# Embedding lookups, pairwise bilinear field interactions and a three-layer ReLU MLP

A Trainium2 kernel in raw Bass, and a series of changes to it. Each change is traced through the code, then its result is given.

Four hot units of two fields are picked by one-hot matmuls on three bf16 parts of their tables, and the other sixteen are gathered by Pool into six `gathered` slots, transposed by PE or DVE and saved into `x` by ACT. PE then walks 49 rounds of up to four duos: `interact` writes a bilinear product into one of three `y_ps` slots, DVE multiplies it by the partner fields into one of sixteen `prod` slots, and two rounds later `sum_round` reduces the products into `z_ps` with selector matmuls. In rounds 25 to 47 Pool first adds the two high-half products onto the low-half ones. ACT saves each block of eight rounds into `zT`, and PE runs the three dense layers with ACT doing the ReLUs. Counting semaphores such as `y_ready`, `prod_ready`, `added`, `summed` and `x_ready` order the engines.

## The inputs

The reference program's inputs, by name, type and shape:

~~~text
dense_ctx: float32 [512, 16]
ids: int32 [512, 40]
tbl_0: float32 [125000, 64]
tbl_1: float32 [12500, 64]
tbl_2: float32 [1000, 64]
tbl_3: float32 [1000, 64]
tbl_4: float32 [1000, 64]
tbl_5: float32 [125000, 64]
tbl_6: float32 [1250, 64]
tbl_7: float32 [12500, 64]
tbl_8: float32 [1250, 64]
tbl_9: float32 [12500, 64]
tbl_10: float32 [12500, 64]
tbl_11: float32 [125000, 64]
tbl_12: float32 [1000, 64]
tbl_13: float32 [12500, 64]
tbl_14: float32 [1250, 64]
tbl_15: float32 [12500, 64]
tbl_16: float32 [1250, 64]
tbl_17: float32 [1000, 64]
tbl_18: float32 [1250, 64]
tbl_19: float32 [1250, 64]
tbl_20: float32 [1250, 64]
tbl_21: float32 [1250, 64]
tbl_22: float32 [1250, 64]
tbl_23: float32 [1250, 64]
tbl_24: float32 [1000, 64]
tbl_25: float32 [1250, 64]
tbl_26: float32 [12500, 64]
tbl_27: float32 [1000, 64]
tbl_28: float32 [1000, 64]
tbl_29: float32 [1000, 64]
tbl_30: float32 [1250, 64]
tbl_31: float32 [1250, 64]
tbl_32: float32 [1000, 64]
tbl_33: float32 [1000, 64]
tbl_34: float32 [1000, 64]
tbl_35: float32 [1000, 64]
tbl_36: float32 [1000, 64]
tbl_37: float32 [1000, 64]
tbl_38: float32 [1250, 64]
tbl_39: float32 [1250, 64]
W_top1: float32 [796, 512]
b_top1: float32 [512]
W_top2: float32 [512, 256]
b_top2: float32 [256]
W_top3: float32 [256, 1]
L0_rec_W: float32 [780, 64, 64]
~~~

## The kernel

This version passes the check below.

~~~python
from contextlib import ExitStack
import concourse.bass as bass
from concourse import mybir
F32 = mybir.dt.float32
I32 = mybir.dt.int32
I16 = mybir.dt.int16
BF16 = mybir.dt.bfloat16
ALU = mybir.AluOpType
ACT = mybir.ActivationFunctionType
ROWS = 128
BANK = 512
FIELDS = 40
DIM = 64
BATCH = 512
DENSE = 16
CHUNKS = BATCH // ROWS
UNITS = FIELDS // 2
QUAD = 32
ROUND = 4
DUO_SLOTS = 3
PROD_ROUNDS = 4
PROD_SLOTS = PROD_ROUNDS * ROUND
LAG = 2
GATHER_SLOTS = 6
W_SLOTS = 8
PAIRED = 14
QUADS = (UNITS - PAIRED) // 2
BLOCK_ROUNDS = QUAD // 4
GATHER_LEAD = 8
FOLDED = range(11, 18)
GATHERED_FIRST = 24
def pair_index(i, j):
    return i * FIELDS - i * (i + 1) // 2 + (j - i - 1)
HOT_FIELDS = [2, 3, 4, 12, 17, 24, 27, 28]
HOT_UNITS = len(HOT_FIELDS) // 2
LANES = 128
WARM_UP = 8
PARTS = 3
FIELD_ORDER = HOT_FIELDS + [f for f in range(FIELDS) if f not in HOT_FIELDS]
def fields_of(u):
    return FIELD_ORDER[2 * u], FIELD_ORDER[2 * u + 1]
class Plan:
    def __init__(self):
        pairs = []
        for u in range(PAIRED):
            pairs += [("pair", k, u) for k in range(u - u % 2)]
            if u % 4 == 3:
                pairs += self.mixed(u)
        full = len(pairs) // ROUND
        self.rounds = [pairs[i * ROUND:(i + 1) * ROUND] for i in range(full)]
        self.quad_start = []
        inside = pairs[full * ROUND:]
        for c in range(QUADS):
            u = PAIRED + 2 * c
            self.quad_start.append(len(self.rounds))
            if u % 4 == 2:
                inside += self.mixed(u + 1)
            if len(inside) == ROUND:
                self.rounds.append(inside)
                inside = []
            for k in range(0, u, 2):
                self.rounds.append([("low", k, c), ("low", k + 1, c), ("high", k, c), ("high", k + 1, c)])
        if inside:
            self.rounds.append(inside)
        assert all(len(r) == ROUND for r in self.rounds[:-1])
        self.duos = [d for r in self.rounds for d in r]
        self.blocks = -(-len(self.rounds) // BLOCK_ROUNDS)
        assert len(self.rounds) == BLOCK_ROUNDS * (self.blocks - 1) + 1 and ROUND * 4 + DENSE == QUAD
        self.gather_after = self.gather_times()
        self.added = []
        for r in range(self.quad_start[0] + 2, len(self.rounds)):
            if self.is_quad(r) and self.gather_after[-1] <= ROUND * (r + 1):
                self.added.append(r)
    def gather_times(self):
        parts = 2 * CHUNKS
        after = [0] * GATHERED_FIRST + list(range(1, parts * (UNITS - HOT_UNITS) - GATHERED_FIRST + 1))
        for u in range(HOT_UNITS + GATHERED_FIRST // parts, UNITS):
            assert after[parts * (u + 1 - HOT_UNITS) - 1] + GATHER_LEAD <= self.transposed_at(u)
        for u in range(HOT_UNITS + GATHER_SLOTS, UNITS):
            assert after[parts * (u - HOT_UNITS)] > self.transposed_at(u - GATHER_SLOTS)
        return after
    def mixed(self, u):
        return [(f"mix{n}", u - 3, u) for n in range(3)]
    def by_pe(self, u):
        return len([v for v in range(HOT_UNITS, u + 1) if v not in FOLDED])
    def is_quad(self, r):
        return self.rounds[r][0][0] == "low"
    def first_round(self, u):
        if u >= PAIRED:
            return self.quad_start[(u - PAIRED) // 2]
        return next(d for d, duo in enumerate(self.duos) if u in duo[1:]) // ROUND
    def transposed_at(self, u):
        if u <= HOT_UNITS:
            return 0
        if u >= FOLDED.start:
            gathered = 2 * CHUNKS * (u + 1 - HOT_UNITS) - GATHERED_FIRST + GATHER_LEAD
            return max(ROUND * -(-gathered // ROUND), self.transposed_at(u - 1) // ROUND * ROUND + ROUND)
        return next(d for d, duo in enumerate(self.duos) if u in duo[1:])
    def tile_pairs(self, d, half):
        kind, k, c = self.duos[d]
        if kind.startswith("mix"):
            row, columns = self.mixture(kind, k)[half]
            return tuple((fields_of(row)[half], fields_of(unit)[field], slice(0, DIM)) for unit, field in columns)
        i = fields_of(k)[half]
        if kind == "pair":
            return tuple((i, j, slice(0, DIM)) for j in fields_of(c))
        part = slice(0, DIM // 2) if kind == "low" else slice(DIM // 2, DIM)
        u = PAIRED + 2 * c
        return tuple((i, j, part) for j in fields_of(u) + fields_of(u + 1))
    def mixture(self, kind, k):
        m = k + 2
        return {
            "mix0": ((k, ((k + 1, 0), (k + 1, 1))), (m, ((m + 1, 0), (m + 1, 1)))),
            "mix1": ((m, ((m, 1), (m + 1, 1))), (k, ((k, 0), (k + 1, 0)))),
            "mix2": ((m + 1, ((m, 0), (m + 1, 1))), (k + 1, ((k, 1), (k + 1, 0)))),
        }[kind]
    def place(self, d, half):
        r, n = divmod(d, ROUND)
        row = 4 * (r % BLOCK_ROUNDS)
        if not self.is_quad(r):
            row += 2 * (n // 2)
        return r // BLOCK_ROUNDS, 2 * (n % 2) + half, row
def dlrm_tower(nc, ids, hot_ids, lane_rows, tables, w1_in, w2_in, head_in, dense_in, w_in, identity, selector, out):
    plan = Plan()
    NBLK = plan.blocks
    H1 = w1_in.shape[2]
    H2 = w2_in.shape[2]
    M1, M2 = H1 // ROWS, H2 // ROWS
    with ExitStack() as ctx:
        def sb(name, shape, dt=F32):
            return ctx.enter_context(nc.sbuf_tensor(name, shape, dt))
        def psum(name, shape):
            return ctx.enter_context(nc.psum_tensor(name, shape, F32))
        def sem(name):
            return ctx.enter_context(nc.semaphore(name))
        ids_sb = sb("ids_sb", [ROWS, CHUNKS, FIELDS], I32)
        ident = sb("ident", [ROWS, ROWS])
        select = sb("select", [ROWS, 2, 2 * QUAD])
        per_lane = lane_rows.shape[1]
        lane_rows_sb = sb("lane_rows_sb", [LANES, per_lane])
        gathered = sb("gathered", [ROWS, GATHER_SLOTS, CHUNKS, 2 * DIM])
        x = sb("x", [ROWS, UNITS, BATCH])
        x_mix = sb("x_mix", [ROWS, 4, BATCH])
        x_quad = sb("x_quad", [ROWS, 2 * QUADS, BATCH])
        x_fold = sb("x_fold", [ROWS, 2, CHUNKS, 2 * DIM])
        w = sb("w", [ROWS, W_SLOTS, ROUND, ROWS])
        prod = sb("prod", [ROWS, PROD_SLOTS, 2, BATCH])
        zT = sb("zT", [ROWS, NBLK, BATCH])
        last_z = sb("last_z", [ROWS, BATCH])
        zeros = last_z[:, :].bitcast(BF16)
        w1 = sb("w1", [ROWS, NBLK, H1])
        w2 = sb("w2", [ROWS, M1, H2])
        head = sb("head", [ROWS, M1 + M2 + M2 * QUAD])
        y_out = sb("y_out", [ROWS, BATCH // 4])
        hot = [prod[:, n // 2, n % 2, :].bitcast(BF16) for n in range(PROD_SLOTS)]
        hot += [x[:, u, :].bitcast(BF16) for u in range(HOT_UNITS, UNITS)]
        hot_tables = [prod[:, PROD_SLOTS - 1 - u, :, :] for u in range(HOT_UNITS)]
        hot_ids_sb = [prod[:, PROD_SLOTS - 1 - HOT_UNITS - u // 2, u % 2, :].bitcast(I16) for u in range(HOT_UNITS)]
        hot_rest = [x_quad[:, 2 * u:2 * u + 2, :] for u in range(QUADS)] + [zT[:, 0:2, :]]
        hot_last = [zT[:, 2 + u, :].bitcast(BF16) for u in range(HOT_UNITS)]
        assert HOT_UNITS * per_lane <= len(hot) and HOT_UNITS <= len(hot_rest) and 2 + HOT_UNITS < NBLK
        h1 = [prod[:, m // 2, m % 2, :] for m in range(M1)]
        h2 = [prod[:, M1 // 2 + m // 2, m % 2, :] for m in range(M2)]
        batch_halves = [slice(0, BATCH // 2), slice(BATCH // 2, BATCH)]
        b1, b2, w3 = head[:, 0:M1], head[:, M1:M1 + M2], head[:, M1 + M2:]
        y_ps = psum("y_ps", [ROWS, DUO_SLOTS, 2, BANK])
        z_ps = psum("z_ps", [ROWS, BANK])
        t_ps = psum("t_ps", [ROWS, BANK])
        hot_ps = [y_ps[:, 2, 0, :], y_ps[:, 2, 1, :], y_ps[:, 1, 0, :], t_ps[:, :]][4 - HOT_UNITS:]
        h1_ps = [t_ps[:, :], y_ps[:, 0, 0, :], y_ps[:, 0, 1, :], y_ps[:, 1, 0, :]]
        h2_ps = [[y_ps[:, 1, 1, :], y_ps[:, 2, 0, :]], h1_ps[0:2]]
        out_ps = y_ps[:, 2, 1, 0:BATCH // 4]
        first_ps = z_ps
        assert M1 == len(h1_ps) and M2 == len(h2_ps[0])
        ids_loaded = sem("ids_loaded")
        ident_loaded = sem("ident_loaded")
        select_loaded = sem("select_loaded")
        head_loaded = sem("head_loaded")
        w1_loaded = sem("w1_loaded")
        dense_loaded = sem("dense_loaded")
        first_half_loaded = sem("first_half_loaded")
        lane_rows_loaded = sem("lane_rows_loaded")
        hot_ids_loaded = [sem(f"hot_ids_loaded{u}") for u in range(HOT_UNITS)]
        hot_tables_loaded = [sem(f"hot_tables_loaded{u}") for u in range(HOT_UNITS)]
        zeros_ready = sem("zeros_ready")
        hot_ready = sem("hot_ready")
        rest_ready = sem("rest_ready")
        last_ready = sem("last_ready")
        hot_picked = sem("hot_picked")
        w_loaded = [sem(f"w_loaded{s}") for s in range(W_SLOTS)]
        unit_gathered = [sem(f"unit_gathered{s}") for s in range(GATHER_SLOTS)]
        unit_transposed = sem("unit_transposed")
        unit_folded = sem("unit_folded")
        x_ready = sem("x_ready")
        quad_ready = sem("quad_ready")
        mix_ready = sem("mix_ready")
        y_ready = sem("y_ready")
        prod_ready = sem("prod_ready")
        added = sem("added")
        summed = sem("summed")
        z_saved = sem("z_saved")
        last_copied = sem("last_copied")
        h1_summed = sem("h1_summed")
        h1_ready = sem("h1_ready")
        h2_summed = sem("h2_summed")
        h2_ready = sem("h2_ready")
        out_summed = sem("out_summed")
        out_ready = sem("out_ready")
        out_stored = sem("out_stored")
        block = ctx.enter_context(nc.Block())
        def upper(numbers):
            return numbers.bitcast(BF16)[:, :, 1::2]
        def copy_last(engine, m):
            for q in range(4):
                at = m * QUAD + ROUND * q
                engine.dma_start(zT[at:at + ROUND, NBLK - 1, :],
                                 last_z[q * QUAD:q * QUAD + ROUND, :]).then_inc(last_copied, 16)
        @block.sync
        def _(sp):
            for u in range(HOT_UNITS):
                sp.dma_start(hot_ids_sb[u],
                             hot_ids[u:u + 1, :].broadcast_to([LANES, 2 * BATCH])).then_inc(hot_ids_loaded[u], 16)
                if u == 0:
                    sp.wait_ge(hot_ids_loaded[0], 16)
            sp.dma_start(ident[:, :], identity).then_inc(ident_loaded, 16)
            for r in range(len(plan.rounds)):
                slot = r % W_SLOTS
                if r == 2:
                    sp.wait_ge(x_ready, 1)
                if r >= W_SLOTS:
                    sp.wait_ge(y_ready, ROUND * (r - W_SLOTS + 1))
                duos = len(plan.rounds[r])
                sp.dma_start(w[:, slot, 0:duos, :],
                             w_in[:, ROUND * r:ROUND * r + duos, :]).then_inc(w_loaded[slot], 16)
            sp.wait_ge(z_saved, NBLK)
            for m in range(M1 // 2):
                copy_last(sp, m)
            sp.wait_ge(out_ready, 1)
            sp.dma_start(out.rearrange("(q b) o -> q (b o)", q=4), y_out[0:ROWS:QUAD, :]).then_inc(out_stored, 16)
            sp.wait_ge(out_stored, 16)
        @block.gpsimd
        def _(pool):
            pool.wait_ge(ids_loaded, 16)
            def gather(g):
                u, part = divmod(g, 2 * CHUNKS)
                s, c = divmod(part, CHUNKS)
                f = fields_of(u)[s]
                slot = u % GATHER_SLOTS
                if part == 0 and u >= HOT_UNITS + GATHER_SLOTS:
                    pool.wait_ge(x_ready, u - GATHER_SLOTS + 1)
                nc.gpsimd.indirect_dma_start(
                    gathered[:, slot, c, s * DIM:(s + 1) * DIM], None, tables[f][:, :],
                    bass.IndirectOffsetOnAxis(ap=ids_sb[:, c, f:f + 1], axis=0),
                ).then_inc(unit_gathered[slot], 16)
            for g in range(2 * CHUNKS * HOT_UNITS, 2 * CHUNKS * UNITS):
                gather(g)
            for r in plan.added:
                for n in range(2):
                    low = (ROUND * r + n) % PROD_SLOTS
                    high = low + 2
                    pool.wait_ge(prod_ready, ROUND * r + n + 3)
                    nc.gpsimd.tensor_tensor(prod[:, low, :, :], prod[:, low, :, :], prod[:, high, :, :],
                                            ALU.add).then_inc(added, 1)
        @block.scalar
        def _(act):
            act.dma_start(lane_rows_sb[:, :], lane_rows).then_inc(lane_rows_loaded, 16)
            act.dma_start(ids_sb[:, :, :], ids).then_inc(ids_loaded, 16)
            half = per_lane // 2 * DIM
            for s, f in enumerate(fields_of(0)):
                act.dma_start(hot_tables[0][:, s, :half], tables[f][:, :half]).then_inc(first_half_loaded, 16)
            for s, f in enumerate(fields_of(0)):
                act.dma_start(hot_tables[0][:, s, half:], tables[f][:, half:]).then_inc(hot_tables_loaded[0], 16)
            act.wait_ge(hot_ids_loaded[0], 16)
            for u in range(1, HOT_UNITS):
                for s, f in enumerate(fields_of(u)):
                    act.dma_start(hot_tables[u][:, s, :], tables[f]).then_inc(hot_tables_loaded[u], 16)
            act.dma_start(select[:, :, :], selector).then_inc(select_loaded, 16)
            act.dma_start(head[:, :], head_in).then_inc(head_loaded, 16)
            for m in range(M1):
                act.dma_start(zT[(m + 1) * QUAD - DENSE:(m + 1) * QUAD, NBLK - 1, :],
                              dense_in).then_inc(dense_loaded, 16)
            def save_x(u):
                if u < HOT_UNITS:
                    act.wait_ge(hot_picked, u + 1)
                    nc.scalar.copy(x[:, u, :], hot_ps[u]).then_inc(x_ready, 1)
                elif u not in FOLDED:
                    act.wait_ge(unit_transposed, plan.by_pe(u))
                    bank = first_ps if u == HOT_UNITS else t_ps
                    nc.scalar.copy(x[:, u, :], bank[:, :]).then_inc(x_ready, 1)
                else:
                    act.wait_ge(unit_folded, u - FOLDED.start + 1)
                    for e in range(ROWS // QUAD):
                        for b in range(ROWS // QUAD):
                            to = x[e * QUAD:(e + 1) * QUAD, u, :].rearrange("e (c b) -> e c b", c=CHUNKS)
                            last = nc.scalar.copy(to[:, :, b * QUAD:(b + 1) * QUAD],
                                                  x_fold[b * QUAD:(b + 1) * QUAD, u % 2, :, e * QUAD:(e + 1) * QUAD])
                    last.then_inc(x_ready, 1)
                if u >= PAIRED:
                    act.wait_ge(x_ready, u + 1)
                    for s in range(2):
                        for h in range(2):
                            n = 2 * (u % 2) + s
                            last = nc.scalar.copy(x_quad[n * QUAD:(n + 1) * QUAD, u - PAIRED - u % 2 + h, :],
                                                  x[s * DIM + h * QUAD:s * DIM + (h + 1) * QUAD, u, :])
                    last.then_inc(quad_ready, 1)
            def save_mixture(k):
                if k:
                    before = next(d for d, duo in enumerate(plan.duos) if duo[0] == "mix2" and duo[1] == k - 4)
                    act.wait_ge(prod_ready, before + 1)
                act.wait_ge(x_ready, k + 4)
                for n, kind in enumerate(("mix1", "mix2")):
                    for half, (_, columns) in enumerate(plan.mixture(kind, k)):
                        for side, (unit, field) in enumerate(columns):
                            copied = nc.scalar.copy(x_mix[side * DIM:(side + 1) * DIM, 2 * n + half, :],
                                                    x[field * DIM:(field + 1) * DIM, unit, :])
                copied.then_inc(mix_ready, 1)
            def save_z(b):
                act.wait_ge(summed, BLOCK_ROUNDS * (b + 1))
                nc.scalar.copy(zT[:, b, :], z_ps[:, :]).then_inc(z_saved, 1)
            for r in range(len(plan.rounds)):
                for d in range(ROUND * r, ROUND * r + len(plan.rounds[r])):
                    for u in range(UNITS):
                        if plan.transposed_at(u) == d:
                            save_x(u)
                            if u % 4 == 3:
                                save_mixture(u - 3)
                if r == 12:
                    act.dma_start(w1[:, :, :], w1_in).then_inc(w1_loaded, 16)
                    act.dma_start(w2[:, :, :], w2_in).then_inc(w1_loaded, 16)
                if (r - LAG) % BLOCK_ROUNDS == BLOCK_ROUNDS - 1 and r >= LAG:
                    save_z((r - LAG) // BLOCK_ROUNDS)
            if (len(plan.rounds) - LAG) // BLOCK_ROUNDS < NBLK - 1:
                save_z(NBLK - 2)
            act.wait_ge(summed, len(plan.rounds))
            nc.scalar.copy(last_z[:, :], z_ps[:, :]).then_inc(z_saved, 1)
            act.wait_ge(z_saved, NBLK)
            for m in range(M1 // 2, M1):
                copy_last(act, m)
            act.wait_ge(head_loaded, 16)
            for m in range(M1):
                act.wait_ge(h1_summed, m + 1)
                nc.scalar.activation(h1[m], h1_ps[m], ACT.Relu, bias=b1[:, m:m + 1]).then_inc(h1_ready, 1)
            for n, part in enumerate(batch_halves):
                for m in range(M2):
                    act.wait_ge(h2_summed, M2 * n + m + 1)
                    nc.scalar.activation(h2[m][:, part], h2_ps[n][m][:, part], ACT.Relu,
                                         bias=b2[:, m:m + 1]).then_inc(h2_ready, 1)
            act.wait_ge(out_summed, 2)
            nc.scalar.copy(y_out[:, :], out_ps).then_inc(out_ready, 1)
        @block.vector
        def _(dve):
            def one_hot(u, chunks):
                dve.wait_ge(hot_ids_loaded[u], 16)
                for q in chunks:
                    nc.vector.tensor_scalar(hot[per_lane * u + q], hot_ids_sb[u], lane_rows_sb[:, q:q + 1], None,
                                            ALU.is_equal).then_inc(hot_ready, 1)
            def split_rest(u):
                dve.wait_ge(hot_tables_loaded[u], 32)
                if u == 0:
                    dve.wait_ge(first_half_loaded, 32)
                nc.vector.tensor_tensor(hot_rest[u], hot_tables[u], upper(hot_tables[u]),
                                        ALU.subtract).then_inc(rest_ready, 1)
            def split_last(u):
                dve.wait_ge(rest_ready, u + 1)
                nc.vector.tensor_tensor(hot_last[u].rearrange("p (s n) -> p s n", s=2), hot_rest[u],
                                        upper(hot_rest[u]), ALU.subtract).then_inc(last_ready, 1)
            nc.vector.memset(zeros[:, :], 0.0).then_inc(zeros_ready, 1)
            dve.wait_ge(lane_rows_loaded, 16)
            every = list(range(per_lane))
            half = per_lane // 2
            one_hot(0, every[:half])
            split_rest(0)
            one_hot(0, every[half:])
            split_last(0)
            for u in range(1, HOT_UNITS):
                early = 3 if u == 1 else 0
                one_hot(u, every[:early])
                split_rest(u)
                one_hot(u, every[early:])
                split_last(u)
            def fold_unit(u):
                turn = (u - HOT_UNITS) // GATHER_SLOTS + 1
                dve.wait_ge(unit_gathered[u % GATHER_SLOTS], 16 * 2 * CHUNKS * turn)
                dve.wait_ge(x_ready, u - 1)
                nc.vector.transpose(x_fold[:, u % 2, :, :],
                                    gathered[:, u % GATHER_SLOTS, :, :]).then_inc(unit_folded, 1)
            have = {"x": 0, "quads": 0}
            for d, (kind, k, c) in enumerate(plan.duos):
                r = d // ROUND
                for u in FOLDED:
                    if plan.transposed_at(u) == d:
                        fold_unit(u)
                if kind in ("low", "high"):
                    if c >= have["quads"]:
                        have["quads"] = c + 1
                        dve.wait_ge(quad_ready, 2 * have["quads"])
                    n = 2 * c if kind == "low" else 2 * c + 1
                    factor = x_quad[:, n:n + 1, :].broadcast_to([ROWS, 2, BATCH])
                else:
                    if c >= have["x"]:
                        have["x"] = c + 1
                        dve.wait_ge(x_ready, have["x"])
                    if kind == "pair":
                        factor = x[:, c:c + 1, :].broadcast_to([ROWS, 2, BATCH])
                    elif kind == "mix0":
                        factor = x[:, k + 1:k + 4:2, :]
                    else:
                        dve.wait_ge(mix_ready, k // 4 + 1)
                        n = 0 if kind == "mix1" else 2
                        factor = x_mix[:, n:n + 2, :]
                dve.wait_ge(y_ready, d + 1)
                if d % ROUND == 0 and r >= PROD_ROUNDS:
                    dve.wait_ge(summed, r - PROD_ROUNDS + 1)
                nc.vector.tensor_tensor(prod[:, d % PROD_SLOTS, :, :], y_ps[:, d % DUO_SLOTS, :, :], factor,
                                        ALU.mult).then_inc(prod_ready, 1)
        @block.tensor
        def _(pe):
            def pick_rows(u, q, part):
                for s in range(2):
                    if part == PARTS - 1:
                        at = s * per_lane * DIM + q * DIM
                        weights = hot_last[u][:, at:at + DIM]
                    else:
                        weights = upper((hot_tables[u], hot_rest[u])[part])[:, s, q * DIM:(q + 1) * DIM]
                    last = nc.tensor.matmul(hot_ps[u][s * DIM:(s + 1) * DIM, :], weights,
                                            hot[per_lane * u + q][:, s * BATCH:(s + 1) * BATCH],
                                            start=q == 0 and part == 0,
                                            stop=q == per_lane - 1 and part == PARTS - 1)
                return last
            def warm_up():
                pe.wait_ge(zeros_ready, 1)
                for _ in range(WARM_UP):
                    nc.tensor.matmul(y_ps[:, 0, 0, :], zeros[:, 0:ROWS], zeros[:, 0:BANK], start=True, stop=True)
            def pick_unit(u):
                half = per_lane // 2
                for q in range(per_lane):
                    if q == 0:
                        pe.wait_ge(hot_tables_loaded[u] if u else first_half_loaded, 32)
                    pe.wait_ge(hot_ready, per_lane * u + q + 1)
                    if u == 0 and q < half:
                        pick_rows(0, q, 0)
                        continue
                    if u == 0 and q == half:
                        pe.wait_ge(hot_tables_loaded[0], 32)
                        pe.wait_ge(rest_ready, 1)
                        for before in range(half):
                            pick_rows(0, before, 1)
                    if q == 0:
                        pe.wait_ge(rest_ready, u + 1)
                    pick_rows(u, q, 0)
                    pick_rows(u, q, 1)
                if u == HOT_UNITS - 1:
                    transpose_unit(HOT_UNITS)
                pe.wait_ge(last_ready, u + 1)
                for q in range(per_lane):
                    last = pick_rows(u, q, 2)
                last.then_inc(hot_picked, 1)
            def transpose_unit(u):
                turn = (u - HOT_UNITS) // GATHER_SLOTS + 1
                if u == HOT_UNITS:
                    pe.wait_ge(ident_loaded, 16)
                pe.wait_ge(unit_gathered[u % GATHER_SLOTS], 16 * 2 * CHUNKS * turn)
                if u == HOT_UNITS:
                    bank = first_ps
                else:
                    bank = t_ps
                    pe.wait_ge(x_ready, u)
                for c in range(CHUNKS):
                    last = nc.tensor.transpose(bank[:, c * ROWS:(c + 1) * ROWS],
                                               gathered[:, u % GATHER_SLOTS, c, :], ident[:, :])
                last.then_inc(unit_transposed, 1)
            have = {"x": 0}
            def interact(d):
                kind, k, c = plan.duos[d]
                r = d // ROUND
                if d % ROUND == 0:
                    pe.wait_ge(w_loaded[r % W_SLOTS], 16 * (r // W_SLOTS + 1))
                units = [row for row, _ in plan.mixture(kind, k)] if kind.startswith("mix") else [k, k]
                need = max(units) + 1
                if d == 1:
                    need = max(need, HOT_UNITS - 1)
                if need > have["x"]:
                    pe.wait_ge(x_ready, need)
                    have["x"] = need
                if d >= DUO_SLOTS:
                    pe.wait_ge(prod_ready, d - DUO_SLOTS + 1)
                for half in range(2):
                    rows = slice(half * DIM, half * DIM + DIM)
                    last = nc.tensor.matmul(y_ps[:, d % DUO_SLOTS, half, :], w[rows, r % W_SLOTS, d % ROUND, :],
                                            x[rows, units[half], :], start=True, stop=True)
                last.then_inc(y_ready, 1)
            def sum_round(r):
                b, _, row = plan.place(ROUND * r, 0)
                quad = plan.is_quad(r)
                if row == 0 and b:
                    pe.wait_ge(z_saved, b)
                closes = row == QUAD - 4 or r == len(plan.rounds) - 1
                if r in plan.added:
                    pe.wait_ge(added, 2 * (plan.added.index(r) + 1))
                    duos = range(ROUND * r, ROUND * r + 2)
                else:
                    duos = range(ROUND * r, ROUND * r + len(plan.rounds[r]))
                    pe.wait_ge(prod_ready, duos[-1] + 1)
                for d in duos:
                    for half in range(2):
                        _, q, row = plan.place(d, half)
                        last = nc.tensor.matmul(z_ps[q * QUAD:(q + 1) * QUAD, :],
                                                select[:, 1 if quad else 0, QUAD - row:2 * QUAD - row],
                                                prod[:, d % PROD_SLOTS, half, :],
                                                start=(r % BLOCK_ROUNDS == 0 and d < ROUND * r + 2),
                                                stop=closes and d >= duos[-1] - 1)
                last.then_inc(summed, 1)
            def layer1(m, blocks, first=False, last=False):
                for b in blocks:
                    rows = slice(m * QUAD, (m + 1) * QUAD) if b == NBLK - 1 else slice(0, ROWS)
                    done = nc.tensor.matmul(h1_ps[m], w1[rows, b, m * ROWS:(m + 1) * ROWS], zT[rows, b, :],
                                            start=first and b == blocks[0], stop=last and b == blocks[-1])
                return done
            warm_up()
            for r in range(len(plan.rounds)):
                for d in range(ROUND * r, ROUND * r + len(plan.rounds[r])):
                    for u in range(UNITS):
                        if plan.transposed_at(u) == d:
                            if u < HOT_UNITS:
                                pick_unit(u)
                            elif u > HOT_UNITS and u not in FOLDED:
                                transpose_unit(u)
                    interact(d)
                if r == LAG:
                    pe.wait_ge(select_loaded, 16)
                if r >= LAG:
                    sum_round(r - LAG)
            sum_round(len(plan.rounds) - LAG)
            pe.wait_ge(w1_loaded, 32)
            full = list(range(NBLK - 1))
            layer1(0, full[:-1], first=True)
            pe.wait_ge(z_saved, NBLK - 1)
            layer1(0, full[-1:])
            for r in range(len(plan.rounds) - LAG + 1, len(plan.rounds)):
                sum_round(r)
            for m in range(1, M1 - 1):
                layer1(m, full, first=True)
            pe.wait_ge(dense_loaded, 16 * M1)
            pe.wait_ge(last_copied, 16 * 4 * M1)
            for m in range(M1 - 1):
                layer1(m, [NBLK - 1], last=True).then_inc(h1_summed, 1)
            layer1(M1 - 1, [NBLK - 1], first=True)
            layer1(M1 - 1, full, last=True).then_inc(h1_summed, 1)
            def layer2(n, m):
                for k in range(M1):
                    if n == 0 and m == 0:
                        pe.wait_ge(h1_ready, k + 1)
                    last = nc.tensor.matmul(h2_ps[n][m][:, batch_halves[n]], w2[:, k, m * ROWS:(m + 1) * ROWS],
                                            h1[k][:, batch_halves[n]], start=(k == 0), stop=(k == M1 - 1))
                last.then_inc(h2_summed, 1)
            def layer3(n):
                for k in range(M2):
                    pe.wait_ge(h2_ready, M2 * n + k + 1)
                    for q in (2 * n, 2 * n + 1):
                        last = nc.tensor.matmul(out_ps[q * QUAD:(q + 1) * QUAD, :], w3[:, k * QUAD:(k + 1) * QUAD],
                                                h2[k][:, q * ROWS:(q + 1) * ROWS],
                                                start=(k == 0), stop=(k == M2 - 1))
                last.then_inc(out_summed, 1)
            layer2(0, 0)
            layer2(0, 1)
            layer2(1, 0)
            pe.wait_ge(head_loaded, 16)
            layer3(0)
            layer2(1, 1)
            layer3(1)
def kernel(**inputs):
    import numpy as np
    import concourse.bacc as bacc
    from concourse.bass_utils import run_bass_kernel_spmd
    plan = Plan()
    identity = np.eye(ROWS, dtype=np.float32)
    selector = np.zeros((ROWS, 2, 2 * QUAD), np.float32)
    for e in range(ROWS):
        selector[e, 0, QUAD + e // DIM] = 1.0
        selector[e, 1, QUAD + e // QUAD] = 1.0
    W = np.asarray(inputs["L0_rec_W"])
    w_rows = np.zeros((ROWS, len(plan.duos), ROWS), np.float32)
    W_top1 = np.asarray(inputs["W_top1"])
    w1_rows = np.zeros((ROWS, plan.blocks, W_top1.shape[1]), np.float32)
    parts = [(m, slice(m * ROWS, (m + 1) * ROWS)) for m in range(W_top1.shape[1] // ROWS)]
    for d in range(len(plan.duos)):
        for half in range(2):
            b, q, row = plan.place(d, half)
            for side, pair in enumerate(plan.tile_pairs(d, half)):
                i, j, part = pair
                p = pair_index(min(i, j), max(i, j))
                n = part.stop - part.start
                w_rows[half * DIM:(half + 1) * DIM, d, side * n:(side + 1) * n] = (W[p] if i < j else W[p].T)[:, part]
                if b < plan.blocks - 1:
                    w1_rows[q * QUAD + row + side, b] = W_top1[p]
                else:
                    for m, columns in parts:
                        w1_rows[m * QUAD + ROUND * q + row + side, b, columns] = W_top1[p, columns]
    pairs = FIELDS * (FIELDS - 1) // 2
    for m, columns in parts:
        w1_rows[(m + 1) * QUAD - DENSE:(m + 1) * QUAD, plan.blocks - 1, columns] = W_top1[pairs:, columns]
    def by_rows(a):
        a = np.asarray(a)
        return a.reshape(-1, ROWS, a.shape[-1] if a.ndim > 1 else 1).transpose(1, 0, 2)
    w2_rows = by_rows(inputs["W_top2"])
    w3_rows = np.zeros((ROWS, w2_rows.shape[2] // ROWS, QUAD), np.float32)
    w3_rows[:, :, 0] = by_rows(inputs["W_top3"])[:, :, 0]
    head = np.concatenate([by_rows(inputs[n])[:, :, 0] for n in ("b_top1", "b_top2")]
                          + [w3_rows.reshape(ROWS, -1)], axis=1)
    nc = bacc.Bacc("TRN2", target_bir_lowering=False, num_devices=1)
    arrays = {}
    def given(name, array):
        array = np.ascontiguousarray(array)
        arrays[name] = array
        return nc.dram_tensor(name, array.shape, mybir.dt.from_np(array.dtype), kind="ExternalInput").ap()
    hot_rows = inputs[f"tbl_{HOT_FIELDS[0]}"].shape[0]
    per_lane = -(-hot_rows // LANES)
    lane_rows = np.arange(LANES * per_lane, dtype=np.float32).reshape(LANES, -1)
    hot_ids = np.ascontiguousarray(np.asarray(inputs["ids"])[:, HOT_FIELDS].T).view(np.int16)[:, ::2]
    hot_ids = hot_ids.reshape(HOT_UNITS, 2 * BATCH)
    assert LANES * per_lane < 2 ** 15
    def table(f):
        rows = np.asarray(inputs[f"tbl_{f}"])
        if f in HOT_FIELDS:
            rows = np.concatenate([rows, np.zeros((LANES * per_lane - len(rows), DIM), np.float32)])
            rows = rows.reshape(LANES, per_lane * DIM)
        return given(f"in_tbl_{f}", rows)
    tables = [table(f) for f in range(FIELDS)]
    ids = given("ids_rows", np.asarray(inputs["ids"]).reshape(CHUNKS, ROWS, FIELDS).transpose(1, 0, 2))
    out = nc.dram_tensor("out_0", (BATCH, 1), F32, kind="ExternalOutput").ap()
    dlrm_tower(nc, ids, given("hot_ids", hot_ids), given("lane_rows", lane_rows), tables, given("w1_rows", w1_rows), given("w2_rows", w2_rows), given("head_rows", head),
               given("dense_rows", np.asarray(inputs["dense_ctx"]).T), given("w_rows", w_rows),
               given("identity", identity), given("selector", selector), out)
    r = run_bass_kernel_spmd(nc, [arrays], core_ids=[0])
    return r.results[0]["out_0"]
~~~

## The check

Each version is built for the chip and then run in the instruction-level simulator with its race detector on. The run must end, and the outputs must be finite and agree with the reference within bounds. A version can fail by a data race (a PSUM bank conflict among them), a semaphore race, a deadlock, NaN or inf, wrong values, a read of memory that it has not written, or a refusal by the build. The simulator fills memory that was never written with NaN and refuses most reads of bytes that still belong to an earlier tile.

## Change 1, to the kernel above

~~~diff
--- before.py
+++ after.py
@@ -197,6 +197,7 @@
         y_ready = sem("y_ready")
         prod_ready = sem("prod_ready")
         added = sem("added")
+        accumulated = [sem(f"accumulated{n}") for n in range(PROD_ROUNDS)]
         summed = sem("summed")
         z_saved = sem("z_saved")
         last_copied = sem("last_copied")
@@ -252,15 +253,23 @@
                     gathered[:, slot, c, s * DIM:(s + 1) * DIM], None, tables[f][:, :],
                     bass.IndirectOffsetOnAxis(ap=ids_sb[:, c, f:f + 1], axis=0),
                 ).then_inc(unit_gathered[slot], 16)
-            for g in range(2 * CHUNKS * HOT_UNITS, 2 * CHUNKS * UNITS):
-                gather(g)
-            for r in plan.added:
-                for n in range(2):
-                    low = (ROUND * r + n) % PROD_SLOTS
-                    high = low + 2
-                    pool.wait_ge(prod_ready, ROUND * r + n + 3)
-                    nc.gpsimd.tensor_tensor(prod[:, low, :, :], prod[:, low, :, :], prod[:, high, :, :],
+            first = 2 * CHUNKS * HOT_UNITS
+            g = first
+            for r in range(len(plan.rounds)):
+                while g - first < len(plan.gather_after) and plan.gather_after[g - first] < ROUND * (r + 1):
+                    gather(g)
+                    g += 1
+                if r in plan.added:
+                    low = ROUND * r % PROD_SLOTS
+                    pool.wait_ge(prod_ready, ROUND * r + 3)
+                    nc.gpsimd.tensor_tensor(prod[:, low, :, :], prod[:, low, :, :], prod[:, low + 2, :, :],
                                             ALU.add).then_inc(added, 1)
+                    pool.wait_ge(prod_ready, ROUND * r + 4)
+                    turn = plan.added.index(r) // PROD_ROUNDS
+                    if turn:
+                        pool.wait_ge(accumulated[r % PROD_ROUNDS], 16 * turn)
+                    nc.gpsimd.dma_start(prod[:, low + 1, :, :], prod[:, low + 3, :, :],
+                                        accum_op=ALU.add).then_inc(accumulated[r % PROD_ROUNDS], 16)
         @block.scalar
         def _(act):
             act.dma_start(lane_rows_sb[:, :], lane_rows).then_inc(lane_rows_loaded, 16)
@@ -496,7 +505,9 @@
                     pe.wait_ge(z_saved, b)
                 closes = row == QUAD - 4 or r == len(plan.rounds) - 1
                 if r in plan.added:
-                    pe.wait_ge(added, 2 * (plan.added.index(r) + 1))
+                    nth = plan.added.index(r)
+                    pe.wait_ge(added, nth + 1)
+                    pe.wait_ge(accumulated[r % PROD_ROUNDS], 16 * (nth // PROD_ROUNDS + 1))
                     duos = range(ROUND * r, ROUND * r + 2)
                 else:
                     duos = range(ROUND * r, ROUND * r + len(plan.rounds[r]))
~~~

The change interleaves the gathers with the rounds on the Pool queue and replaces the second add of each added round by an accumulating DMA counted on `accumulated`. Two things are to be checked: whether the Pool queue's waits on `x_ready`, `prod_ready` and `accumulated` form no cycle with `sum_round`, and whether each wait on `accumulated[r % PROD_ROUNDS]` passes only once round `r`'s DMA has landed.

On Pool, only part 0 of units 10 to 19 waits on `x_ready`. The largest count, 14 for unit 19, belongs to a gather whose `gather_after` is 97, so it is queued in round 24's turn, ahead of the first add in round 25. Unit 13, which gives that count, is folded and saved at duo 64. `sum_round(25)`, the first to wait on Pool, follows `interact(111)`. For round `r` Pool needs `prod_ready` up to `ROUND * r + 4`; PE has issued those duos already, and the `summed` count that DVE needs for them is `r - 3`. The last gather sits behind round 25's DMA and is needed at duo 112. No circle closes.

`plan.added.index(r)` is `r - 25`, so each of the four semaphores serves every fourth round. Pool waits for `16 * turn` before issuing, which leaves one DMA in flight per semaphore, and PE's next multiple of 16 needs all of round `r`'s increments. Round `r + 4`'s DMA waits for products whose multiplies wait for `summed` at `r + 1`, hence comes after PE's wait.

Verdict: it passes the check.

Result: the version passed the check.

## Change 2, on top of change 1

~~~diff
--- before.py
+++ after.py
@@ -197,7 +197,6 @@
         y_ready = sem("y_ready")
         prod_ready = sem("prod_ready")
         added = sem("added")
-        accumulated = [sem(f"accumulated{n}") for n in range(PROD_ROUNDS)]
         summed = sem("summed")
         z_saved = sem("z_saved")
         last_copied = sem("last_copied")
@@ -247,8 +246,8 @@
                 s, c = divmod(part, CHUNKS)
                 f = fields_of(u)[s]
                 slot = u % GATHER_SLOTS
-                if part == 0 and u >= HOT_UNITS + GATHER_SLOTS:
-                    pool.wait_ge(x_ready, u - GATHER_SLOTS + 1)
+                if plan.gather_after[g - first]:
+                    pool.wait_ge(prod_ready, plan.gather_after[g - first])
                 nc.gpsimd.indirect_dma_start(
                     gathered[:, slot, c, s * DIM:(s + 1) * DIM], None, tables[f][:, :],
                     bass.IndirectOffsetOnAxis(ap=ids_sb[:, c, f:f + 1], axis=0),
@@ -260,16 +259,12 @@
                     gather(g)
                     g += 1
                 if r in plan.added:
-                    low = ROUND * r % PROD_SLOTS
-                    pool.wait_ge(prod_ready, ROUND * r + 3)
-                    nc.gpsimd.tensor_tensor(prod[:, low, :, :], prod[:, low, :, :], prod[:, low + 2, :, :],
-                                            ALU.add).then_inc(added, 1)
-                    pool.wait_ge(prod_ready, ROUND * r + 4)
-                    turn = plan.added.index(r) // PROD_ROUNDS
-                    if turn:
-                        pool.wait_ge(accumulated[r % PROD_ROUNDS], 16 * turn)
-                    nc.gpsimd.dma_start(prod[:, low + 1, :, :], prod[:, low + 3, :, :],
-                                        accum_op=ALU.add).then_inc(accumulated[r % PROD_ROUNDS], 16)
+                    for n in range(2):
+                        low = (ROUND * r + n) % PROD_SLOTS
+                        high = low + 2
+                        pool.wait_ge(prod_ready, ROUND * r + n + 3)
+                        nc.gpsimd.tensor_tensor(prod[:, low, :, :], prod[:, low, :, :], prod[:, high, :, :],
+                                                ALU.add).then_inc(added, 1)
         @block.scalar
         def _(act):
             act.dma_start(lane_rows_sb[:, :], lane_rows).then_inc(lane_rows_loaded, 16)
@@ -505,9 +500,7 @@
                     pe.wait_ge(z_saved, b)
                 closes = row == QUAD - 4 or r == len(plan.rounds) - 1
                 if r in plan.added:
-                    nth = plan.added.index(r)
-                    pe.wait_ge(added, nth + 1)
-                    pe.wait_ge(accumulated[r % PROD_ROUNDS], 16 * (nth // PROD_ROUNDS + 1))
+                    pe.wait_ge(added, 2 * (plan.added.index(r) + 1))
                     duos = range(ROUND * r, ROUND * r + 2)
                 else:
                     duos = range(ROUND * r, ROUND * r + len(plan.rounds[r]))
~~~

The change returns the second add of each added round to `tensor_tensor`, drops `accumulated`, and makes `gather` wait on `prod_ready` instead of `x_ready`. Two things are to be checked: whether `prod_ready` at `plan.gather_after[g - first]` implies that the previous unit in that `gathered` slot has been read, and whether `added` at `2 * (plan.added.index(r) + 1)` covers both adds of round `r`.

Part 0 of unit `u` reuses the slot of unit `u - 6`. For `u` from 10 to 19 its `gather_after` runs 25, 33 and on by 8 to 97. At the first duo whose column unit is `u - 6`, which is duo 7, 11, 15, 21, 30, 38, 46, 56, 69 or 81, DVE waits for `x_ready` at `u - 5`. ACT raises that count after copying the transposed unit, so the slot has been read by then. Each duo lies below its `gather_after`, so `prod_ready` covers the read.

An assert keeps the last count of each unit from 7 on at least `GATHER_LEAD` below `transposed_at(u)`. Only the last gather stands behind an add: round 25's adds need 104, as it does itself, and PE needs it at duo 112.

Each added round makes two increments of `added`. By the Trainium skill's GPSIMD Engine Reference a core finishes its share of one instruction before the next, and completion takes all eight cores. The adds therefore complete in order, and `2 * (plan.added.index(r) + 1)` is reached only after both adds of round `r`.

Verdict: it passes the check.

Result: the version passed the check.

## Change 3, on top of change 1

~~~diff
--- before.py
+++ after.py
@@ -197,7 +197,7 @@
         y_ready = sem("y_ready")
         prod_ready = sem("prod_ready")
         added = sem("added")
-        accumulated = [sem(f"accumulated{n}") for n in range(PROD_ROUNDS)]
+        accumulated = [sem(f"accumulated{n}") for n in range(2)]
         summed = sem("summed")
         z_saved = sem("z_saved")
         last_copied = sem("last_copied")
@@ -247,8 +247,8 @@
                 s, c = divmod(part, CHUNKS)
                 f = fields_of(u)[s]
                 slot = u % GATHER_SLOTS
-                if part == 0 and u >= HOT_UNITS + GATHER_SLOTS:
-                    pool.wait_ge(x_ready, u - GATHER_SLOTS + 1)
+                if plan.gather_after[g - first]:
+                    pool.wait_ge(prod_ready, plan.gather_after[g - first])
                 nc.gpsimd.indirect_dma_start(
                     gathered[:, slot, c, s * DIM:(s + 1) * DIM], None, tables[f][:, :],
                     bass.IndirectOffsetOnAxis(ap=ids_sb[:, c, f:f + 1], axis=0),
@@ -265,11 +265,8 @@
                     nc.gpsimd.tensor_tensor(prod[:, low, :, :], prod[:, low, :, :], prod[:, low + 2, :, :],
                                             ALU.add).then_inc(added, 1)
                     pool.wait_ge(prod_ready, ROUND * r + 4)
-                    turn = plan.added.index(r) // PROD_ROUNDS
-                    if turn:
-                        pool.wait_ge(accumulated[r % PROD_ROUNDS], 16 * turn)
                     nc.gpsimd.dma_start(prod[:, low + 1, :, :], prod[:, low + 3, :, :],
-                                        accum_op=ALU.add).then_inc(accumulated[r % PROD_ROUNDS], 16)
+                                        accum_op=ALU.add).then_inc(accumulated[r % 2], 16)
         @block.scalar
         def _(act):
             act.dma_start(lane_rows_sb[:, :], lane_rows).then_inc(lane_rows_loaded, 16)
@@ -507,7 +504,7 @@
                 if r in plan.added:
                     nth = plan.added.index(r)
                     pe.wait_ge(added, nth + 1)
-                    pe.wait_ge(accumulated[r % PROD_ROUNDS], 16 * (nth // PROD_ROUNDS + 1))
+                    pe.wait_ge(accumulated[r % 2], 16 * (nth // 2 + 1))
                     duos = range(ROUND * r, ROUND * r + 2)
                 else:
                     duos = range(ROUND * r, ROUND * r + len(plan.rounds[r]))
~~~

The change cuts `accumulated` to two semaphores, removes Pool's wait on `accumulated` before the accumulating DMAs, and makes `gather` wait on `prod_ready`. Two things are to be checked: whether round `r`'s DMA has landed before round `r + 2`'s can increment the same `accumulated[r % 2]`, and whether `prod_ready` at `plan.gather_after[g - first]` implies that the `gathered` slot's previous unit has been read.

Rounds 25 and 27 are the first and third of `plan.added`, and both DMAs end in `.then_inc(accumulated[r % 2], 16)` on `accumulated[1]`. For round 25 PE waits for 16. Before round 27's DMA Pool waits for `prod_ready` at 112. DVE's first multiply of round 27 waits for `summed` at 24, which `sum_round(23)` gives, and Pool's own wait on `accumulated` is deleted. Round 27's DMA can therefore start while round 25's is in flight and PE is still waiting in `sum_round(25)`.

The Trainium skill's DMA: Bandwidth & Descriptors states that each of 16 engines posts its own increment, and that a second DMA's early completions can fill a shared count. Fifteen from round 25 and one from round 27 make 16, and PE reads `prod` slot 5 partly unadded.

The gathers hold: part 0 of units 10 to 19 waits for `prod_ready` at 25 to 97, past the duos 7 to 81 where DVE waited for the leaving unit's `x_ready`. The semaphore race on `accumulated[1]` remains, and it is real on a chip.

Verdict: it fails with a semaphore race.

Result: the version failed with a semaphore race.

~~~text
SemaphoreRace: Pool (I-663) increments semaphore 144:accumulated1 from 16 to 32 and is not ordered after PE (I-2478)'s wait for it >= 16, which can be met by Pool (I-651) (incremented it to 16) and also by this update: on hardware the wait may pass after either.
~~~
